# Synchronisation of the tile-order and tile-value matmul results between the tensor and vector engines in the prepare stage

A Trainium2 kernel in raw Bass, reviewed for correctness before it was run.

## The reference

~~~python
import numpy as np
import jax
import jax.numpy as jnp
def _softmax(x, axis=-1):
    return jax.nn.softmax(x, axis=axis)
def _gelu(x):
    return jax.nn.gelu(x, approximate=True)
def _silu(x):
    return jax.nn.silu(x)
def _sigmoid(x):
    return jax.nn.sigmoid(x)
def _layernorm(x, axis=-1, eps=1e-05):
    m = jnp.mean(x, axis=axis, keepdims=True)
    v = jnp.var(x, axis=axis, keepdims=True)
    return (x - m) / jnp.sqrt(v + eps)
def _scatter_add(tgt, idx, src, axis=0):
    return tgt.at[idx].add(src)
def _segment_sum(src, seg, n):
    return jax.ops.segment_sum(src, seg, n)
kernel_name = 'mk_gnn_resnorm_d2_gnn_r8_479746'
def setup_inputs(seed: int=0):
    np.random.seed(seed)
    _w = jnp.asarray
    def _rec_inputs():
        import jax
        import jax.numpy as jnp
        _gk = jax.random.key(seed)
        x = -0.0003713 + 1 * jax.random.normal(jax.random.fold_in(_gk, 1), (6250, 128), jnp.float32)
        _s = jax.random.randint(jax.random.fold_in(_gk, 2), (100000,), 0, 6250, jnp.int32)
        _d = jax.random.randint(jax.random.fold_in(_gk, 3), (100000,), 0, 6250, jnp.int32)
        _loop = jnp.arange(6250, dtype=jnp.int32)
        src = jnp.concatenate([_s, _d, _loop])
        dst = jnp.concatenate([_d, _s, _loop])
        _o = jnp.argsort(dst, stable=True)
        src = src[_o]
        dst = dst[_o]
        edge_attr_128 = -5.16925e-05 + 1.00005 * jax.random.normal(jax.random.fold_in(_gk, 11), (206250, 128), jnp.float32)
        edge_type_8 = jax.random.randint(jax.random.fold_in(_gk, 13), (206250,), 0, 8, jnp.int32)
        return (x, src, dst, edge_attr_128, edge_type_8)
    x, src, dst, edge_attr_128, edge_type_8 = _rec_inputs()
    def _L0_gnn_setup():
        import jax, jax.numpy as jnp
        import numpy as np
        N_ENT = 12500
        def _rgcn_layer(x, W, SW, b, src, dst, rel):
            xt = jnp.einsum('nd,rde->rne', x, W)
            msg = xt[rel, src]
            agg = jax.ops.segment_sum(msg, dst, num_segments=x.shape[0])
            return jax.nn.relu(agg + x @ SW + b)
        key = jax.random.key(seed)
        ks = jax.random.split(key, 8)
        d, R, E = (128, 8, 75000)
        scale = 1.0 / np.sqrt(d)
        return {'entity_emb': jax.random.normal(ks[0], (N_ENT, d), dtype=jnp.float32), 'w1': jax.random.normal(ks[1], (R, d, d), dtype=jnp.float32) * scale, 'sl1': jax.random.normal(ks[2], (d, d), dtype=jnp.float32) * scale, 'b1': jnp.zeros((d,), dtype=jnp.float32), 'w2': jax.random.normal(ks[3], (R, d, d), dtype=jnp.float32) * scale, 'sl2': jax.random.normal(ks[4], (d, d), dtype=jnp.float32) * scale, 'b2': jnp.zeros((d,), dtype=jnp.float32), 'edge_index': jax.random.randint(ks[5], (2, E), 0, N_ENT, dtype=jnp.int64), 'edge_type': jax.random.randint(ks[6], (E,), 0, R, dtype=jnp.int64)}
    _L0_gnn_all = _L0_gnn_setup()
    _L0_gnn_in = {k: v for k, v in _L0_gnn_all.items() if k in ('w1', 'sl1', 'b1', 'w2', 'sl2', 'b2')}
    del _L0_gnn_all
    def _L1_gnn_setup():
        import jax, jax.numpy as jnp
        import numpy as np
        N, E, H, NH, HD = (6250, 100000, 128, 8, 16)
        def _layernorm(x, g, b, eps=1e-05):
            mu = jnp.mean(x, axis=-1, keepdims=True)
            var = jnp.mean(jnp.square(x - mu), axis=-1, keepdims=True)
            return (x - mu) * jax.lax.rsqrt(var + eps) * g + b
        key = jax.random.key(seed)
        ks = jax.random.split(key, 24)
        w = lambda k, shape, s=0.05: jax.random.normal(k, shape, jnp.float32) * s
        return {'x': jax.random.normal(ks[0], (N, H), jnp.float32), 'edge_index': jax.random.randint(ks[1], (2, E), 0, N, dtype=jnp.int64), 'curv': jax.random.normal(ks[2], (E, H), jnp.float32), 'Wq': w(ks[3], (H, H)), 'bq': jnp.zeros((H,), jnp.float32), 'Wk': w(ks[4], (H, H)), 'bk': jnp.zeros((H,), jnp.float32), 'Wv': w(ks[5], (H, H)), 'bv': jnp.zeros((H,), jnp.float32), 'Wo': w(ks[6], (H, H)), 'bo': jnp.zeros((H,), jnp.float32), 'Wc': w(ks[7], (H, NH)), 'bc': jnp.zeros((NH,), jnp.float32), 'W1': w(ks[8], (H, 4 * H)), 'b1': jnp.zeros((4 * H,), jnp.float32), 'W2': w(ks[9], (4 * H, H)), 'b2': jnp.zeros((H,), jnp.float32), 'g1': jnp.ones((H,), jnp.float32), 'be1': jnp.zeros((H,), jnp.float32), 'g2': jnp.ones((H,), jnp.float32), 'be2': jnp.zeros((H,), jnp.float32)}
    _L1_gnn_all = _L1_gnn_setup()
    _L1_gnn_in = {k: v for k, v in _L1_gnn_all.items() if k in ('Wq', 'bq', 'Wk', 'bk', 'Wv', 'bv', 'Wo', 'bo', 'Wc', 'bc', 'W1', 'b1', 'W2', 'b2', 'g1', 'be1', 'g2', 'be2')}
    del _L1_gnn_all
    return {'x': x, 'src': src, 'dst': dst, 'edge_attr_128': edge_attr_128, 'edge_type_8': edge_type_8, 'L0_gnn_w1': _L0_gnn_in['w1'], 'L0_gnn_sl1': _L0_gnn_in['sl1'], 'L0_gnn_b1': _L0_gnn_in['b1'], 'L0_gnn_w2': _L0_gnn_in['w2'], 'L0_gnn_sl2': _L0_gnn_in['sl2'], 'L0_gnn_b2': _L0_gnn_in['b2'], 'L1_gnn_Wq': _L1_gnn_in['Wq'], 'L1_gnn_bq': _L1_gnn_in['bq'], 'L1_gnn_Wk': _L1_gnn_in['Wk'], 'L1_gnn_bk': _L1_gnn_in['bk'], 'L1_gnn_Wv': _L1_gnn_in['Wv'], 'L1_gnn_bv': _L1_gnn_in['bv'], 'L1_gnn_Wo': _L1_gnn_in['Wo'], 'L1_gnn_bo': _L1_gnn_in['bo'], 'L1_gnn_Wc': _L1_gnn_in['Wc'], 'L1_gnn_bc': _L1_gnn_in['bc'], 'L1_gnn_W1': _L1_gnn_in['W1'], 'L1_gnn_b1': _L1_gnn_in['b1'], 'L1_gnn_W2': _L1_gnn_in['W2'], 'L1_gnn_b2': _L1_gnn_in['b2'], 'L1_gnn_g1': _L1_gnn_in['g1'], 'L1_gnn_be1': _L1_gnn_in['be1'], 'L1_gnn_g2': _L1_gnn_in['g2'], 'L1_gnn_be2': _L1_gnn_in['be2']}
def reference(x, src, dst, edge_attr_128, edge_type_8, L0_gnn_w1, L0_gnn_sl1, L0_gnn_b1, L0_gnn_w2, L0_gnn_sl2, L0_gnn_b2, L1_gnn_Wq, L1_gnn_bq, L1_gnn_Wk, L1_gnn_bk, L1_gnn_Wv, L1_gnn_bv, L1_gnn_Wo, L1_gnn_bo, L1_gnn_Wc, L1_gnn_bc, L1_gnn_W1, L1_gnn_b1, L1_gnn_W2, L1_gnn_b2, L1_gnn_g1, L1_gnn_be1, L1_gnn_g2, L1_gnn_be2):
    import jax
    import jax.numpy as jnp
    def _L0_gnn_ref(entity_emb, w1, sl1, b1, w2, sl2, b2, edge_index, edge_type):
        import jax, jax.numpy as jnp
        import numpy as np
        N_ENT = 12500
        def _rgcn_layer(x, W, SW, b, src, dst, rel):
            xt = jnp.einsum('nd,rde->rne', x, W)
            msg = xt[rel, src]
            agg = jax.ops.segment_sum(msg, dst, num_segments=x.shape[0])
            return jax.nn.relu(agg + x @ SW + b)
        src, dst = (edge_index[0], edge_index[1])
        x = _rgcn_layer(entity_emb, w1, sl1, b1, src, dst, edge_type)
        x = _rgcn_layer(x, w2, sl2, b2, src, dst, edge_type)
        return x
    def _L1_gnn_ref(x, edge_index, curv, Wq, bq, Wk, bk, Wv, bv, Wo, bo, Wc, bc, W1, b1, W2, b2, g1, be1, g2, be2):
        import jax, jax.numpy as jnp
        import numpy as np
        N, E, H, NH, HD = (6250, 100000, 128, 8, 16)
        def _layernorm(x, g, b, eps=1e-05):
            mu = jnp.mean(x, axis=-1, keepdims=True)
            var = jnp.mean(jnp.square(x - mu), axis=-1, keepdims=True)
            return (x - mu) * jax.lax.rsqrt(var + eps) * g + b
        num_nodes = x.shape[0]
        src, tgt = (edge_index[0], edge_index[1])
        x_norm = _layernorm(x, g1, be1)
        q = (x_norm @ Wq + bq).reshape(num_nodes, NH, HD)
        k = (x_norm @ Wk + bk).reshape(num_nodes, NH, HD)
        v = (x_norm @ Wv + bv).reshape(num_nodes, NH, HD)
        scores = jnp.einsum('ehd,ehd->eh', q[src], k[tgt]) / np.sqrt(HD).astype(np.float32)
        scores = scores + (curv @ Wc + bc)
        smax = jax.ops.segment_max(scores, tgt, num_segments=num_nodes)
        p = jnp.exp(scores - smax[tgt])
        ssum = jax.ops.segment_sum(p, tgt, num_segments=num_nodes)
        probs = p / ssum[tgt]
        messages = (probs[:, :, None] * v[tgt]).reshape(scores.shape[0], -1)
        out = jnp.zeros_like(x).at[src].add(messages)
        out = out @ Wo + bo
        x = x + out
        x_norm2 = _layernorm(x, g2, be2)
        ffn_out = jax.nn.relu(x_norm2 @ W1 + b1) @ W2 + b2
        return x + ffn_out
    edge_index = jnp.stack([src, dst])
    x = _layernorm(x + _L0_gnn_ref(x, L0_gnn_w1, L0_gnn_sl1, L0_gnn_b1, L0_gnn_w2, L0_gnn_sl2, L0_gnn_b2, edge_index, edge_type_8), axis=-1)
    x = _layernorm(x + _L1_gnn_ref(x, edge_index, edge_attr_128, L1_gnn_Wq, L1_gnn_bq, L1_gnn_Wk, L1_gnn_bk, L1_gnn_Wv, L1_gnn_bv, L1_gnn_Wo, L1_gnn_bo, L1_gnn_Wc, L1_gnn_bc, L1_gnn_W1, L1_gnn_b1, L1_gnn_W2, L1_gnn_b2, L1_gnn_g1, L1_gnn_be1, L1_gnn_g2, L1_gnn_be2), axis=-1)
    return x
_drawn_inputs = setup_inputs
def setup_inputs(seed=0):
    import zlib
    import numpy as np
    out = dict(_drawn_inputs(seed))
    spreads = {'L0_gnn_b1': (0.0, 0.326),
     'L0_gnn_b2': (0.0, 2.0),
     'L1_gnn_bq': (0.0, 2.0),
     'L1_gnn_bk': (0.0, 2.0),
     'L1_gnn_bv': (0.0, 0.1),
     'L1_gnn_bo': (0.0, 0.1),
     'L1_gnn_bc': (0.0, 2.0),
     'L1_gnn_b1': (0.0, 0.1),
     'L1_gnn_b2': (0.0, 0.1),
     'L1_gnn_g1': (1.0, 0.2),
     'L1_gnn_be1': (0.0, 0.51),
     'L1_gnn_g2': (1.0, 0.2),
     'L1_gnn_be2': (0.0, 0.334)}
    factors = {'edge_attr_128': 3.062, 'L1_gnn_Wc': 3.063, 'L1_gnn_Wk': 2.912}
    for name, (base, spread) in spreads.items():
        noise = np.random.default_rng([zlib.crc32(name.encode()), seed]).standard_normal(out[name].shape)
        drawn = base * np.exp(spread * noise) if base else spread * noise
        out[name] = jnp.asarray(drawn.astype(out[name].dtype))
    for name, factor in factors.items():
        out[name] = (out[name] * factor).astype(out[name].dtype)
    return out
~~~

## The kernel before

This version failed with a data race:

~~~text
PsumBankConflict: PSUM bank conflict (core 0): DVE READ(stage1_cnt_ps) and the earlier PE WRITE(stage1_cnt_ps) both use PSUM bank 0, partitions 0-31, and nothing orders them: the earlier instruction is PE instruction #59 and engine DVE is only synchronized with PE instructions through #49. Two engines may not access one 2048-byte PSUM bank within the same 32-partition quadrant at the same time, reads included and whether or not their bytes overlap (here partitions 0-127 on PE and 0-0 on DVE): the bank is one single-ported RAM per partition and the hardware does not arbitrate. On trn2 the NEFF runs to completion and NRT reports TRAINIUM_NC_ERROR_TYPE_PSUM_COLLISION (NRT_EXEC_COMPLETED_WITH_ERR, code 1004), a colliding read can return corrupted data and a colliding Activation or DVE write is mostly dropped; measured for every pairing of a PE write, an Activation read or write and a DVE read or write in one block, clean across quadrants and across banks. Order the two with a semaphore wait, or put them on different banks. (neuron-cc's scheduler fences such pairs, in a pass concourse does not run; Tile serializes the accesses to each PSUM bank.)
Prior Instruction I-421 :  PE Matmult out=[dt.float32@stage1_cnt_ps_set+43:[[512, 128], [1, 3]]] in=[dt.float32@stage1_wval_set:[[3, 49], [1, 3]], dt.float32@big_set+11136:[[23296, 49], [1, 128]]] start_tensor_calc=True stop_tensor_calc=True tile_size=(64, 128) tile_position=(0, 0) 
[cut]
~~~

Parts that the change does not touch are left out, as marked.

~~~python
import concourse.bass as bass
from concourse import mybir
from contextlib import ExitStack
FP32 = mybir.dt.float32
I32 = mybir.dt.int32
I16 = mybir.dt.int16
BF16 = mybir.dt.bfloat16
ALU = mybir.AluOpType
ACT = mybir.ActivationFunctionType
AX = mybir.AxisListType
P = 128
N = 6250
E = 206250
D = 128
R = 8
H = 8
HD = D // H
FF = 4 * D
W = -(-N // P)
BT = 4
BATCHES = -(-W // BT)
NT = BATCHES * BT
NP = NT * P
KC = -(-(E // P + W) // P)
K = KC * P
G = 4
SLOTS = 4
TURNS = K // (SLOTS * G)
GROUPS = K // G
EP = 125
BIG = 1.0e30
PARTS = 8
GP = GROUPS // PARTS
TP = GP * G
SET = 5
PAIRS = SET * GP
LAG = SLOTS
FIRST = GP + LAG
SETS = PARTS * GP
LAST = FIRST + SETS
ROW = D + 4
ELSEWHERE = 65536.0
assert GROUPS % PARTS == 0 and GP % SLOTS == 0 and TP + W - 1 <= PAIRS
EPS = 1e-5
MARKS = 2 * (P + 1) + 3 * P
class Memory:
    def __init__(self, nc, stack, stage):
        self.nc, self.stack, self.stage = nc, stack, stage
        self.sem_stack, self.sems = stack, []
    def sb(self, name, shape, dt=FP32):
        return self.stack.enter_context(self.nc.sbuf_tensor(self.stage + name, shape, dt))
    def ps(self, name, shape, dt=FP32):
        return self.stack.enter_context(self.nc.psum_tensor(self.stage + name, shape, dt))
    def sem(self, name):
        self.sems.append(self.sem_stack.enter_context(self.nc.semaphore(self.stage + name)))
        return self.sems[-1]
def ring_index(pool, sem, value, passed):
    pool.wait_ge(sem, value)
    pool.sem_inc(passed, 1)
def prepare(nc, m, t, src, dst, rel, x, w_all, d):
    ROWS = E // EP
    region = lambda a: t["big"][:, a * K:(a + 1) * K]
    by_tile = lambda a: a.rearrange("p (c e) -> p c e", e=P)
    row_first_i, row_first = m.sb("row_first_i", [EP, 1], I32), m.sb("row_first", [EP, 1])
    limit, begun = m.sb("limit", [EP, W + 1]), m.sb("begun", [EP, W + 1])
    ones = m.sb("ones", [P, W])
    edge, row_of, row_i, inside = (m.sb(n, [W, 2], dt) for n, dt in (
        ("edge", FP32), ("row_of", FP32), ("row_i", I32), ("inside", FP32)))
    probe_i = [region(a)[0:W, 0:ROWS].bitcast(I32) for a in (3, 4)]
    probe = [region(a)[0:W, 0:ROWS] for a in (8, 0)]
    below = region(1)[0:W, 0:ROWS]
    before = t["before"]
    wend, wni = m.sb("wend", [W, 2]), m.sb("wni", [W, 1], I32)
    wn, rank = m.sb("wn", [W, 2]), m.sb("rank", [W, 2])
    size, sized = m.sb("size", [W, 1]), m.sb("sized", [W, W])
    smaller, ranked = m.sb("smaller", [W, W]), m.sb("ranked", [W, W])
    wtile, wval = m.sb("wtile", [W, 2]), m.sb("wval", [W, 3])
    tile_no, hot, started = (region(a)[0:W, :] for a in (5, 6, 7))
    tval = m.sb("tval", [P, KC, 3])
    tno, raw, start, lead, until = (m.sb(n, [P, KC]) for n in ("tno", "raw", "start", "lead", "until"))
    start_i, win_i = (m.sb(n, [P, KC], I32) for n in ("start_i", "win_i"))
    rows_i = [region(a).bitcast(I32) for a in (0, 1, 2)]
    row, source, target, penalty = (by_tile(region(a)) for a in (3, 4, 5, 6))
    valid, key, off, first, last = (by_tile(region(a)) for a in (7, 8, 0, 3, 4))
    ends = m.sb("ends", [P, KC, 2])
    marks = m.sb("marks", [P, KC, MARKS], BF16)
    target16 = m.sb("target16", [P, KC, P], BF16)
    block_i = region(2).bitcast(I32)
    XS, YS = 4, 3
    STEPS = [(n, min(2, W - n)) for n in range(0, W, 2)]
    wrel = m.sb("wrel", [D, R * D])
    xin = [m.sb(f"xin{q}", [P, 2, D]) for q in range(XS)]
    xo = [t["big"][:, 9 * K + q * 2 * R * D:9 * K + (q + 1) * 2 * R * D].rearrange("p (a e) -> p a e", a=2)
          for q in range(YS)]
    HALF = R * D // 2
    cnt_ps = m.ps("cnt_ps", [P, 512])
    tr_ps = [m.ps(f"tr_ps{b}", [P, 512]) for b in range(2)]
    ps_t = m.ps("ps_t", [P, 512])
    ps_x = [m.ps(f"ps_x{b}", [P, 512]) for b in range(4)]
    (s_dst, s_pool, s_v, s_pe, s_tab, s_tab2, s_tr, s_cp, s_tile, s_link, s_w, s_t, s_xts, s_x, s_out) = (
        m.sem("p_" + n) for n in (
            "dst", "const", "vector", "tensor", "table", "table_back", "transposed", "copied", "tile_rows", "link",
            "weights", "x_transposed", "x_kept", "product", "out"))
    s_in = [m.sem(f"p_in{q}") for q in range(XS)]
    s_st = [m.sem(f"p_stored{q}") for q in range(YS)]
    s_rows = t["landed"][0]
    add_landed(t, [(2 + 3 * KC) * 16, 0, 0, 0])
    PROBED, DST_IN, ALL_IN = 32, (2 + KC) * 16, (2 + 3 * KC) * 16
    CH = [(c0, min(G, KC - c0)) for c0 in range(0, KC, G)]
    BEGUN, ROW, WN, SIZED, SMALLER, WVAL, RANKED, TVAL, START, MARKED, NUMBERED = range(1, 12)
    ROW_COUNT, SIZES, FIRSTS, ORDER, TILES = 2, 3, 4, 5, 6
    LATE, LAST = 19, len(STEPS) - 1
    block = m.stack.enter_context(nc.Block())
    @block.sync
    def _(sp):
        with nc.allow_non_contiguous_dma(reason="one word per row"):
            sp.dma_start(row_first_i[:, :], dst.rearrange("(p n) -> p n", p=EP)[:, 0:1]).then_inc(s_dst, 16)
        def load(k):
            n, c = STEPS[k]
            if (n + c) * P <= N:
                sp.dma_start(xin[k % XS][:, 0:c, :], x[n * P:(n + c) * P, :].rearrange("(a p) e -> p a e", p=P))\
                    .then_inc(s_in[k % XS], 16)
            else:
                assert c == 1
                sp.dma_start(xin[k % XS][0:N - n * P, 0, :], x[n * P:N, :]).then_inc(s_in[k % XS], 16)
        load(0)
        sp.dma_start(wrel[:, :].rearrange("d (r e) -> d r e", r=R), w_all.rearrange("r d e -> d r e"))\
            .then_inc(s_w, 16)
        for k in range(1, XS):
            load(k)
        for k, (n, c) in enumerate(STEPS):
            sp.wait_ge(s_out, 2 * (n + c))
            sp.dma_start(d["xt"][n * P:(n + c) * P, :].rearrange("(a p) e -> p a e", p=P), xo[k % YS][:, 0:c, :])\
                .then_inc(s_st[k % YS], 16)
            if k + XS <= LAST:
                sp.wait_ge(s_t, k + 1)
                load(k + XS)
            if k == 9:
                sp.wait_ge(s_v, START)
                with nc.allow_non_contiguous_dma(reason="a few thousand words, once"):
                    sp.dma_start(d["tiles"][0].rearrange("(c p) -> p c", p=P), start_i[:, :]).then_inc(s_tab, 16)
                    sp.dma_start(d["tiles"][1].rearrange("(c p) -> p c", p=P), win_i[:, :]).then_inc(s_tab, 16)
            if k == 13:
                sp.wait_ge(s_tab, 32)
                sp.dma_start(t["first_edge"][:, :], d["tiles"][0:1, :]).then_inc(s_tab2, 16)
                sp.dma_start(t["window"][:, :], d["tiles"][1:2, :]).then_inc(s_tab2, 16)
            if k == LATE:
                sp.wait_ge(s_v, MARKED)
                sp.dma_start(d["targets"].rearrange("(c p e) -> p c e", p=P, e=P), target16[:, :, :])\
                    .then_inc(s_tile, 16)
                sp.dma_start(d["tile_marks"].rearrange("(c p) e -> p c e", p=P), marks[:, :, :]).then_inc(s_tile, 16)
                with nc.allow_non_contiguous_dma(reason="a few thousand words, once"):
                    sp.dma_start(d["keys"].rearrange("(c p e) -> p c e", p=P, e=2), ends[:, :, :])\
                        .then_inc(s_tile, 16)
        for q in range(YS):
            sp.wait_ge(s_st[q], len(STEPS[q::YS]) * 16)
        sp.wait_ge(s_tab2, 32)
        sp.wait_ge(s_tile, 48)
    @block.gpsimd
    def _(pool):
        f = dict(allow_small_or_imprecise_dtypes=True)
        pool.iota(limit[:, :], pattern=[[P, W + 1]], base=0, channel_multiplier=0, **f).then_inc(s_pool, 1)
        pool.memset(ones[:, :], 1.0).then_inc(s_pool, 1)
        pool.memset(t["ident"][:, :], 0.0).then_inc(s_pool, 1)
        pool.memset(before[:, :], 1.0).then_inc(s_pool, 1)
        pool.wait_ge(s_pool, 4)
        pool.affine_select(out=t["ident"][:, :], in_=t["ident"][:, :], compare_op=ALU.not_equal, fill=1.0,
                           base=0, pattern=[[-1, P]], channel_multiplier=1).then_inc(s_pool, 1)
        pool.affine_select(out=before[:, :], in_=before[:, :], compare_op=ALU.is_gt, fill=0.0,
                           base=0, pattern=[[1, P]], channel_multiplier=-1).then_inc(s_pool, 1)
        pool.iota(edge[:, :], pattern=[[P, 2]], base=0, channel_multiplier=P, **f).then_inc(s_pool, 1)
        pool.iota(wval[:, 2:3], pattern=[[0, 1]], base=0, channel_multiplier=P, **f).then_inc(s_pool, 1)
        pool.iota(t["lane"][:, :], pattern=[[0, 1]], base=0, channel_multiplier=1, **f).then_inc(s_pool, 1)
        pool.iota(t["iota"][:, :], pattern=[[1, P]], base=0, channel_multiplier=0, **f).then_inc(s_pool, 1)
        pool.iota(t["iota16"][:, :], pattern=[[1, P]], base=0, channel_multiplier=0, **f).then_inc(s_pool, 1)
        pool.wait_ge(s_v, ROW)
        for j in range(2):
            pool.indirect_dma_start(probe_i[j], None, dst.rearrange("(p n) -> p n", p=EP),
                                    bass.IndirectOffsetOnAxis(ap=row_i[:, j:j + 1], axis=0)).then_inc(s_rows, 16)
        pool.iota(tile_no, pattern=[[1, K]], base=0, channel_multiplier=0, **f).then_inc(s_pool, 1)
        pool.iota(tno[:, :], pattern=[[P * P, KC]], base=0, channel_multiplier=P, **f).then_inc(s_pool, 1)
        pool.memset(t["nodes_a"][:, W * P:NP], 0.0).then_inc(s_pool, 1)
        pool.wait_ge(s_v, START)
        for a, v in ((0, dst), (1, src), (2, rel)):
            for c in range(KC):
                pool.indirect_dma_start(
                    rows_i[a][:, c * P:(c + 1) * P], None, v.rearrange("(e a) -> e a", a=1),
                    bass.IndirectOffsetOnAxis(ap=start_i[:, c:c + 1], axis=0)).then_inc(s_rows, 16)
    EARLY_CONST, CONST = 11, 14
    @block.tensor
    def _(pe):
        pe.wait_ge(s_pool, EARLY_CONST)
        pe.wait_ge(s_v, BEGUN)
        for j in range(2):
            nc.tensor.matmul(cnt_ps[0:W, j:j + 1], begun[:, j:j + W], ones[0:EP, 0:1],
                             start=True, stop=True).then_inc(s_pe, 1)
        def order(k):
            if k == 4:
                pe.wait_ge(s_v, SIZED)
                nc.tensor.matmul(cnt_ps[0:W, 64:64 + W], ones[0:W, :], sized[:, :], start=True, stop=True)\
                    .then_inc(s_pe, 1)
            if k == 5:
                pe.wait_ge(s_v, SMALLER)
                nc.tensor.matmul(cnt_ps[0:W, 2:4], smaller[:, :], wn[:, :], start=True, stop=True).then_inc(s_pe, 1)
            if k == 6:
                pe.wait_ge(s_v, RANKED)
                nc.tensor.matmul(cnt_ps[0:1, 128:128 + W], wval[:, 2:3], ranked[:, :], start=True, stop=True)\
                    .then_inc(s_pe, 1)
                for c in range(KC):
                    done = nc.tensor.matmul(cnt_ps[:, 16 + 3 * c:19 + 3 * c], hot[:, c * P:(c + 1) * P], wval[:, :],
                                            start=True, stop=True)
                done.then_inc(s_pe, 1)
        turned = [0]
        def turn(rows):
            for c0, cn in CH:
                if turned[0] >= 2:
                    pe.wait_ge(s_cp, turned[0] - 1)
                for j in range(cn):
                    done = nc.tensor.transpose(tr_ps[turned[0] % 2][:, j * P:(j + 1) * P], rows[:, c0 + j, :],
                                               t["ident"][:, :])
                done.then_inc(s_tr, 1)
                turned[0] += 1
        pe.wait_ge(s_w, 16)
        for k in range(-1, LAST + 1):
            if k < LAST:
                pe.wait_ge(s_in[(k + 1) % XS], ((k + 1) // XS + 1) * 16)
                if k >= 0:
                    pe.wait_ge(s_xts, k + 1)
                for j in range(STEPS[k + 1][1]):
                    done = nc.tensor.transpose(ps_t[:, j * P:(j + 1) * P], xin[(k + 1) % XS][:, j, :],
                                               t["ident"][:, :])
                done.then_inc(s_t, 1)
            if k >= 0:
                pe.wait_ge(s_xts, k + 1)
                n, c = STEPS[k]
                for j in range(2 * n, 2 * (n + c)):
                    if j >= 4:
                        pe.wait_ge(s_out, j - 3)
                    nc.tensor.matmul(ps_x[j % 4][:, :], t["nodes_a"][:, j // 2 * P:(j // 2 + 1) * P],
                                     wrel[:, j % 2 * HALF:(j % 2 + 1) * HALF], start=True, stop=True).then_inc(s_x, 1)
                order(k)
            if k == LATE:
                pe.wait_ge(s_v, MARKED)
                turn(target)
                turn(penalty)
        pe.wait_ge(s_v, NUMBERED)
        turn(source)
        turn(row)
    @block.scalar
    def _(act):
        turned = [0]
        def keep(name):
            for c0, cn in CH:
                act.wait_ge(s_tr, turned[0] + 1)
                nc.scalar.activation(t[name][:, c0 * P:(c0 + cn) * P], tr_ps[turned[0] % 2][:, 0:cn * P],
                                     ACT.Copy).then_inc(s_cp, 1)
                turned[0] += 1
        for k in range(-1, LAST + 1):
            if k < LAST:
                n, c = STEPS[k + 1]
                act.wait_ge(s_t, k + 2)
                nc.scalar.activation(t["nodes_a"][:, n * P:(n + c) * P], ps_t[:, 0:c * P], ACT.Copy).then_inc(s_xts, 1)
            if k >= 0:
                n, c = STEPS[k]
                if k >= YS:
                    act.wait_ge(s_st[k % YS], k // YS * 16)
                for j in range(2 * n, 2 * (n + c)):
                    act.wait_ge(s_x, j + 1)
                    nc.scalar.activation(xo[k % YS][:, j // 2 - n, j % 2 * HALF:(j % 2 + 1) * HALF],
                                         ps_x[j % 4][:, :], ACT.Copy).then_inc(s_out, 1)
            if k == LATE:
                keep("target")
                keep("penalty")
        keep("source")
        keep("row")
    @block.vector
    def _(v):
        n = [0]
        def link(ins):
            n[0] += 1
            ins.then_inc(s_link, 1)
            v.wait_ge(s_link, n[0])
        v.wait_ge(s_pool, EARLY_CONST)
        v.wait_ge(s_dst, 16)
        link(nc.vector.tensor_copy(row_first[:, :], row_first_i[:, :]))
        nc.vector.tensor_scalar(begun[:, :], limit[:, :], row_first[:, 0:1], None, ALU.is_gt).then_inc(s_v, 1)
        v.wait_ge(s_pe, ROW_COUNT)
        link(nc.vector.tensor_scalar(row_of[:, :], cnt_ps[0:W, 0:2], -1.0, 0.0, ALU.add, ALU.max))
        nc.vector.tensor_copy(row_i[:, :], row_of[:, :]).then_inc(s_v, 1)
        link(nc.vector.memset(wn[:, 1:2], 1.0))
        v.wait_ge(s_rows, PROBED)
        for j in range(2):
            link(nc.vector.tensor_copy(probe[j], probe_i[j]))
        for j in range(2):
            link(nc.vector.tensor_scalar(below, probe[j], edge[:, j:j + 1], 0.0, ALU.is_lt, ALU.add,
                                         accum_out=inside[:, j:j + 1]))
        link(nc.vector.scalar_tensor_tensor(wend[:, :], row_of[:, :], float(ROWS), inside[:, :], ALU.mult, ALU.add))
        link(nc.vector.scalar_tensor_tensor(size[:, :], wend[:, 1:2], float(P - 1), wend[:, 0:1],
                                            ALU.add, ALU.subtract))
        link(nc.vector.tensor_copy(wni[:, :], size[:, :]))
        link(nc.vector.tensor_scalar(wni[:, :], wni[:, :], 7, None, ALU.arith_shift_right))
        nc.vector.tensor_copy(wn[:, 0:1], wni[:, :]).then_inc(s_v, 1)
        v.wait_ge(s_v, WN)
        link(nc.vector.scalar_tensor_tensor(size[:, :], wn[:, 0:1], 64.0, t["lane"][0:W, :], ALU.mult, ALU.add))
        nc.vector.tensor_scalar(sized[:, :], t["ident"][0:W, 0:W], size[:, 0:1], None, ALU.mult).then_inc(s_v, 1)
        v.wait_ge(s_pe, SIZES)
        nc.vector.tensor_scalar(smaller[:, :], cnt_ps[0:W, 64:64 + W], size[:, 0:1], None, ALU.is_gt).then_inc(s_v, 1)
        v.wait_ge(s_pe, FIRSTS)
        link(nc.vector.tensor_copy(rank[:, :], cnt_ps[0:W, 2:4]))
        link(nc.vector.tensor_scalar(wtile[:, 1:2], rank[:, 1:2], W - 1.0, float(K * P), ALU.is_equal, ALU.mult))
        link(nc.vector.tensor_tensor(wtile[:, 1:2], wtile[:, 1:2], wn[:, 0:1], ALU.add))
        link(nc.vector.tensor_tensor(wtile[:, 1:2], wtile[:, 1:2], rank[:, 0:1], ALU.add))
        link(nc.vector.scalar_tensor_tensor(wval[:, 0:1], rank[:, 0:1], -float(P), wend[:, 0:1],
                                            ALU.mult, ALU.add))
        nc.vector.tensor_copy(wval[:, 1:2], wend[:, 1:2]).then_inc(s_v, 1)
        link(nc.vector.tensor_scalar(ranked[:, :], t["iota"][0:W, 0:W], rank[:, 1:2], None, ALU.is_equal))
        v.wait_ge(s_pool, CONST)
        link(nc.vector.tensor_scalar(started, tile_no, rank[:, 0:1], None, ALU.is_ge))
        nc.vector.scalar_tensor_tensor(hot, tile_no, wtile[:, 1:2], started, ALU.is_lt, ALU.mult).then_inc(s_v, 1)
        v.wait_ge(s_pe, ORDER)
        by_half = t["order"][:, :].rearrange("p (w a) -> p w a", a=2)
        for a in range(2):
            link(nc.vector.tensor_scalar(by_half[:, :, a], cnt_ps[0:1, 128:128 + W], float(a * P // 2), None, ALU.add))
        v.wait_ge(s_pe, TILES)
        nc.vector.tensor_copy(tval[:, :, :], cnt_ps[:, 16:16 + 3 * KC].rearrange("p (c v) -> p c v", v=3))\
            .then_inc(s_v, 1)
        v.wait_ge(s_v, TVAL)
        link(nc.vector.tensor_tensor(raw[:, :], tval[:, :, 0], tno[:, :], ALU.add))
        link(nc.vector.tensor_scalar(start[:, :], raw[:, :], float(E - P), None, ALU.min))
        link(nc.vector.tensor_copy(win_i[:, :], tval[:, :, 2]))
        nc.vector.tensor_copy(start_i[:, :], start[:, :]).then_inc(s_v, 1)
        link(nc.vector.tensor_tensor(lead[:, :], raw[:, :], start[:, :], ALU.subtract))
        link(nc.vector.tensor_tensor(until[:, :], tval[:, :, 1], start[:, :], ALU.subtract))
        def over_tiles(a):
            return a.unsqueeze(1).to_broadcast([P, KC, P])
        def over_edges(a):
            return a.unsqueeze(2).to_broadcast([P, KC, P])
        pos = over_tiles(t["iota"][:, :])
        link(nc.vector.tensor_tensor(target, pos, over_edges(lead[:, :]), ALU.is_ge))
        link(nc.vector.tensor_tensor(valid, pos, over_edges(until[:, :]), ALU.is_lt))
        link(nc.vector.tensor_tensor(valid, valid, target, ALU.mult))
        link(nc.vector.tensor_scalar(penalty, valid, BIG, -BIG, ALU.mult, ALU.add))
        starts, goes_on = marks[:, :, 0:P + 1], marks[:, :, P + 1:2 * P + 2]
        own = marks[:, :, 2 * P + 2:MARKS].rearrange("p c (a e) -> p c a e", e=P)
        link(nc.vector.memset(goes_on, 0.0))
        srow, drow, trow = (by_tile(r) for r in (rows_i[1], rows_i[0], rows_i[2]))
        v.wait_ge(s_rows, DST_IN)
        link(nc.vector.tensor_copy(key, drow))
        link(nc.vector.tensor_tensor(target, key, over_edges(tval[:, :, 2]), ALU.subtract))
        link(nc.vector.scalar_tensor_tensor(target, target, 1.0, valid, ALU.add, ALU.mult))
        link(nc.vector.tensor_scalar(target, target, -1.0, None, ALU.add))
        link(nc.vector.tensor_copy(target16[:, :, :], target))
        link(nc.vector.tensor_scalar(off, valid, -2.0 * NP, 2.0 * NP, ALU.mult, ALU.add))
        link(nc.vector.tensor_tensor(first, key, off, ALU.add))
        link(nc.vector.tensor_reduce(ends[:, :, 0], first, AX.X, ALU.min))
        link(nc.vector.scalar_tensor_tensor(last, key, 1.0, valid, ALU.add, ALU.mult))
        link(nc.vector.tensor_scalar(last, last, -1.0, None, ALU.add))
        link(nc.vector.tensor_reduce(ends[:, :, 1], last, AX.X, ALU.max))
        link(nc.vector.tensor_tensor(key, key, over_edges(ends[:, :, 0]), ALU.max))
        link(nc.vector.tensor_tensor(key, key, over_edges(ends[:, :, 1]), ALU.min))
        link(nc.vector.tensor_copy(ends[:, :, :], key[:, :, 0:P:P - 1]))
        link(nc.vector.tensor_tensor(first, key, over_edges(ends[:, :, 0]), ALU.is_equal))
        link(nc.vector.tensor_tensor(last, key, over_edges(ends[:, :, 1]), ALU.is_equal))
        link(nc.vector.tensor_tensor(last, last, first, ALU.is_gt))
        link(nc.vector.tensor_copy(own[:, :, 0, :], first))
        link(nc.vector.tensor_copy(own[:, :, 1, :], last))
        link(nc.vector.tensor_tensor(own[:, :, 2, :], first, last, ALU.is_equal))
        link(nc.vector.tensor_tensor(goes_on[:, :, 1:P], key[:, :, 1:P], key[:, :, 0:P - 1], ALU.is_equal))
        nc.vector.tensor_scalar(starts, goes_on, BIG, -BIG, ALU.mult, ALU.add).then_inc(s_v, 1)
        v.wait_ge(s_rows, ALL_IN)
        link(nc.vector.tensor_copy(source, srow))
        link(nc.vector.tensor_copy(row, trow))
        nc.vector.scalar_tensor_tensor(row, source, float(R), row, ALU.mult, ALU.add).then_inc(s_v, 1)
        v.wait_ge(s_v, NUMBERED)
        v.wait_ge(s_cp, 3 * len(CH))
        link(nc.vector.tensor_copy(block_i, t["source"][:, :]))
        link(nc.vector.tensor_scalar(block_i, block_i, 7, None, ALU.arith_shift_right))
        link(nc.vector.tensor_copy(t["block"][:, :], block_i))
        for q in range(YS):
            v.wait_ge(s_st[q], len(STEPS[q::YS]) * 16)
        link(nc.vector.memset(t["nodes_b"], 0.0))
def batch_rows(table, x, k=0):
    return table[bass.ds(x.at(k) * (BT * P), BT * P), :].rearrange("(a p) e -> p a e", p=P)
def relation_table(nc, m, t, d, w_all, self_w, bias):
    wrel = m.sb("wrel", [D, R * D])
    wself = m.sb("wself", [D, D])
    bcol = m.sb("bcol", [D, 1])
    xts = [m.sb(f"xts{h}", [D, BT * P]) for h in range(2)]
    summed = m.sb("summed", [D, BT * P])
    xo = [t["big"][:, h * BT * R * D:(h + 1) * BT * R * D].rearrange("p (a e) -> p a e", a=BT) for h in range(2)]
    ps_t = m.ps("ps_t", [P, BT * P])
    ps_x = [[m.ps(f"ps_x{half}{b}", [P, 512]) for b in range(2)] for half in range(2)]
    HALF = R * D // 2
    s_w, s_t, s_sum, s_xts, s_keep, s_zero = (
        m.sem(n) for n in ("r_weights", "r_transposed", "r_summed", "r_slot", "r_kept", "r_zeroed"))
    s_x, s_out, s_st = ([m.sem(f"{n}{h}") for h in range(2)] for n in ("r_product", "r_out", "r_stored"))
    block = m.stack.enter_context(nc.Block())
    @block.sync
    def _(sp):
        sp.dma_start(wrel[:, :].rearrange("d (r e) -> d r e", r=R), w_all.rearrange("r d e -> d r e"))\
            .then_inc(s_w, 16)
        sp.dma_start(wself[:, :], self_w).then_inc(s_w, 16)
        with nc.allow_non_contiguous_dma(reason="a bias as a column"):
            sp.dma_start(bcol[:, :], bias.rearrange("(d a) -> d a", a=1)).then_inc(s_w, 16)
        def batch(x):
            if x.live():
                for half in range(2):
                    sp.wait_ge(s_out[half], x.at() * BT + BT)
                sp.dma_start(batch_rows(d["xt"], x), xo[x.slot(0, 2)]).then_inc(s_st[x.slot(0, 2)], 16)
        walk(sp, batch, 2, 0, 2, BATCHES)
        for h in range(2):
            sp.wait_ge(s_st[h], (BATCHES + 1 - h) // 2 * 16)
        sp.wait_ge(s_w, 48)
    @block.tensor
    def _(pe):
        pe.wait_ge(s_w, 48)
        def batch(x):
            if x.live(1):
                if x.live():
                    pe.wait_ge(s_sum, x.at() + 1)
                nc.tensor.matmul(ps_t[:, :], wself[:, :], batch_of(t["nodes_a"], x, 1),
                                 start=True, stop=True).then_inc(s_t, 1)
            if x.live():
                pe.wait_ge(s_xts, x.at() + 1)
                for j in range(BT):
                    for half in range(2):
                        if x.live(-1) or j >= 2:
                            pe.wait_ge(s_out[half], x.at() * BT + j - 1)
                        nc.tensor.matmul(ps_x[half][j % 2][:, :], xts[x.slot(0, 2)][:, j * P:(j + 1) * P],
                                         wrel[:, half * HALF:(half + 1) * HALF], start=True, stop=True)\
                            .then_inc(s_x[half], 1)
        walk(pe, batch, 1, 0, 2, BATCHES)
# ... lines 433 to 527 left out
def aggregate(nc, m, t, d, first, x=None):
# ... lines 529 to 553 left out
    CONST = 1 if first else 3
# ... lines 555 to 591 left out
    def _(pe):
        pe.sem_inc(s_freed, SLOTS)
        pe.wait_ge(s_const, CONST)
        if not first:
            pe.wait_ge(s_link, 1)
            nc.tensor.matmul(ps_first[0:W, 0:PARTS], t["before"][0:W, 0:W], t["part_count"][:, :],
                             start=True, stop=True).then_inc(s_first, 1)
        def group(x):
            if x.live():
# ... lines 601 to 604 left out
                for j in range(G):
                    last = nc.tensor.matmul(ps[h][:, j, :], msg[q][:, j, :], hot[h][:, j, :],
                                            start=True, stop=True)
                last.then_inc(s_freed, 1)
                pe.wait_ge(s_block_hot, x.at() + 1)
# ... lines 610 to 616 left out
                else:
# ... lines 618 to 621 left out
                    nc.tensor.matmul(rank, ones[:, 0:P], base[h][:, :].unsqueeze(1).to_broadcast([W, G, W]),
                                     start=True, stop=False)
                    for j in range(G - 1):
                        nc.tensor.matmul(rank[:, j + 1:G, :], ones16[:, :],
                                         block_hot[h][:, j, :].unsqueeze(1).to_broadcast([P, G - 1 - j, W]),
                                         start=False, stop=False)
                    nc.tensor.matmul(rank, earlier[:, :], block_hot[h][:, :, :], start=False, stop=True)\
                        .then_inc(s_rank, 1)
        walk(pe, group, 0, 0)
# ... lines 631 to 740 left out
def project(nc, m, t, d, self_w, bias, wq, wk, wv, bq, bk, bv, g1, be1):
# ... lines 742 to 769 left out
    STEPS = 7
# ... lines 771 to 801 left out
    def _(pe):
        pe.wait_ge(s_w, 160)
        pe.wait_ge(s_scaled, 2)
        def batch(x):
            if x.live(1):
                if x.live():
                    pe.wait_ge(s_sum, x.at() + 1)
                nc.tensor.matmul(ps_a[:, :], wself[:, :], batch_of(t["nodes_a"], x, 1),
                                 start=True, stop=True).then_inc(s_self, 1)
            if x.live():
                pe.wait_ge(s_norm, x.at() + 1)
# ... lines 813 to 826 left out
            if x.live():
# ... lines 828 to 830 left out
                for j in range(BT):
                    last = nc.tensor.matmul(ps_d[:, j, 0:3 * D], n1t[:, j * P:(j + 1) * P], wqkv[:, :],
                                            start=True, stop=True)
                last.then_inc(s_qkv, 1)
        walk(pe, batch, 1, 0, 2, BATCHES)
# ... lines 836 to 895 left out
def score(nc, m, t, d, curv, wc, bc):
    slots = lambda n, k, shape, dt=FP32: [m.sb(f"{n}{q}", shape, dt) for q in range(k)]
    GH = G * H
# ... lines 899 to 1019 left out
    def _(pe):
        pe.wait_ge(s_w, 16 * (G + 1))
        def group(x):
            if x.live():
# ... lines 1024 to 1028 left out
                for j in range(G):
                    last = nc.tensor.matmul(ps_k[h][:, j * D:(j + 1) * D], of_node[h][:, j * P:(j + 1) * P],
                                            t["nodes_a"][:, bass.ds(w[j], P)], start=True, stop=True)
                last.then_inc(s_k, 1)
            if x.live(-1):
# ... lines 1034 to 1047 left out
            if x.live():
# ... lines 1049 to 1052 left out
                for j in range(G):
                    last = nc.tensor.matmul(ps_s[h][:, j * H:(j + 1) * H], cur_t[h][:, j * P:(j + 1) * P],
                                            wc_sb[:, :], start=True, stop=True)
                last.then_inc(s_s, 1)
        walk(pe, group, 1, 1)
# ... lines 1058 to 1124 left out
def combine(nc, m, t, d):
    L = 2 * K
# ... lines 1127 to 1134 left out
    BEFORE_EXP = 2 * G + 9
    ALL = BEFORE_EXP + 6 + G
# ... lines 1137 to 1185 left out
def scatter(nc, m, t, d):
    slots = lambda n, k, shape, dt=FP32: [m.sb(f"{n}{q}", shape, dt) for q in range(k)]
    GH = G * H
# ... lines 1189 to 1229 left out
    STARTS, HOT, TABLE, CLEAR = SLOTS, SLOTS + 1, SLOTS + 2, SLOTS + 2 + PARTS
    LEAD, REACH = CLEAR + 2, 1 + SLOTS
# ... lines 1232 to 1293 left out
    def _(pool):
        f = dict(allow_small_or_imprecise_dtypes=True)
        pool.iota(pair_no[:, :], pattern=[[1, PAIRS]], base=0, channel_multiplier=0, **f).then_inc(s_const, 1)
        pool.iota(offset[:, :], pattern=[[0, P]], base=int(ELSEWHERE), channel_multiplier=P, **f).then_inc(s_const, 1)
# ... lines 1298 to 1309 left out
    def _(pe):
        pe.sem_inc(s_sum, SLOTS)
        pe.wait_ge(s_val, 16)
        def pairs(x):
            if x.at() == HOT:
                pe.wait_ge(s_pairs, 1)
                nc.tensor.matmul(ps_s[0][0:W, 0:PARTS], t["before"][0:W, 0:W], tiles_in[:, :], start=True, stop=True)\
                    .then_inc(s_edge, 1)
            a = x.at() - TABLE
            if 0 <= a < PARTS:
                pe.wait_ge(s_pairs, 2)
                if a >= 2:
                    pe.wait_ge(s_pair, a - 1)
                nc.tensor.matmul(ps_s[a % 2][:, 0:PAIRS], offset[:, :], begun[:, a, :], start=True, stop=True)
                nc.tensor.matmul(ps_s[a % 2][0:1, 512:512 + PAIRS], ahead[:, a:a + 1], begun[:, a, :],
                                 start=True, stop=True).then_inc(s_edge, 1)
        def group(x):
            if x.fixed():
# ... lines 1328 to 1334 left out
            if x.edge():
# ... lines 1336 to 1340 left out
                for j in range(G):
                    last = nc.tensor.matmul(ps_v[h][:, j * D:(j + 1) * D], of_node[h][:, j * P:(j + 1) * P],
                                            values[:, bass.ds(w[j], P)], start=True, stop=True)
                last.then_inc(s_v, 1)
            if x.sums():
# ... lines 1346 to 1350 left out
                for j in range(SET):
                    last = nc.tensor.matmul(ps_s[h][:, j * P:(j + 1) * P], rows[q][:, j, 0:D], hot[h][:, j, :],
                                            start=True, stop=True)
                last.then_inc(s_sum, 1)
        walk_edges(pe, group, marks, REACH, LEAD)
# ... lines 1356 to 1464 left out
def finish(nc, m, t, d, wo, bo, g2, be2, wf1, bf1, wf2, bf2, out):
    NF = FF // P
# ... lines 1467 to 1526 left out
    def _(pe):
        pe.wait_ge(s_w, 128)
        def batch(x):
# ... lines 1530 to 1545 left out
            if x.live():
                pe.wait_ge(s_n2t, x.at() + 1)
                for c in range(NF):
                    if x.live(-1):
                        pe.wait_ge(s_hid, x.at(-1) * NF + (c + 1))
                    nc.tensor.matmul(ps_f[c][:, :], w1_sb[:, c * P:(c + 1) * P],
                                     n2t.rearrange("p a e -> p (a e)"), start=True, stop=True).then_inc(s_f, 1)
                pe.wait_ge(s_hid, x.at() * NF + NF)
                if x.live(-1):
# ... lines 1555 to 1618 left out
def build(nc, x, src, dst, curv, rel, w1, sl1, b1, w2, sl2, b2, wq, bq, wk, bk, wv, bv, wo, bo, wc, bc,
          wf1, bf1, wf2, bf2, g1, be1, g2, be2, out):
    with ExitStack() as top:
# ... lines 1622 to 1642 left out
        d = {
            "xpad": nc.dram_tensor("xpad", (NP, D), FP32).ap(),
            "tiles": nc.dram_tensor("tiles", (2, K), I32).ap(),
            "xt": nc.dram_tensor("xt", (NP, R * D), FP32).ap(),
            "q": nc.dram_tensor("q", (NP, D), FP32).ap(),
            "v": nc.dram_tensor("v", (NP, D), FP32).ap(),
            "exp": nc.dram_tensor("exp", (K * H, P), FP32).ap(),
            "targets": nc.dram_tensor("targets", (K * P,), BF16).ap(),
            "tile_marks": nc.dram_tensor("tile_marks", (K, MARKS), BF16).ap(),
            "keys": nc.dram_tensor("keys", (K * 2,), FP32).ap(),
            "xl": nc.dram_tensor("xl", (NP, D), FP32).ap(),
            "slots": nc.dram_tensor("slots", (K * P, ROW), FP32).ap(),
# ... lines 1655 to 1666 left out
        stage(prepare, src, dst, rel, x, w1, d)
        stage(aggregate, d, True, x)
        stage(relation_table, d, w2, sl1, b1)
        stage(aggregate, d, False)
# ... lines 1671 to 1675 left out
_INS = ["x", "src", "dst", "edge_attr_128", "edge_type_8",
# ... lines 1677 to 1680 left out
def kernel(**inputs):
# ... lines 1682 to 1687 left out
    for name in _INS:
        a = _np.ascontiguousarray(inputs[name])
        arrays[f"in_{name}_dram"] = a
        args.append(nc.dram_tensor(f"in_{name}_dram", a.shape, _mybir.dt.from_np(a.dtype), kind="ExternalInput").ap())
    args.append(nc.dram_tensor("out_0_dram", (N, D), _mybir.dt.float32, kind="ExternalOutput").ap())
# ... lines 1693 to 1696 left out
~~~

## The change

The prepare stage computes the window order and the per-tile values by small matmuls that all land in one PSUM bank, `cnt_ps`. The change lets the vector engine start reading that bank only when the whole run of matmuls at step 6 is done. One semaphore increment on the last tile matmul now announces both results. The vector engine then takes `tval` first and the `order` table after it, so no read of the bank overlaps a PE write.

~~~diff
--- before.py
+++ after.py
@@ -107,9 +107,9 @@
     add_landed(t, [(2 + 3 * KC) * 16, 0, 0, 0])
     PROBED, DST_IN, ALL_IN = 32, (2 + KC) * 16, (2 + 3 * KC) * 16
     CH = [(c0, min(G, KC - c0)) for c0 in range(0, KC, G)]
     BEGUN, ROW, WN, SIZED, SMALLER, WVAL, RANKED, TVAL, START, MARKED, NUMBERED = range(1, 12)
-    ROW_COUNT, SIZES, FIRSTS, ORDER, TILES = 2, 3, 4, 5, 6
+    ROW_COUNT, SIZES, FIRSTS, TILES = 2, 3, 4, 5
     LATE, LAST = 19, len(STEPS) - 1
     block = m.stack.enter_context(nc.Block())
     @block.sync
     def _(sp):
@@ -203,10 +203,9 @@
                 pe.wait_ge(s_v, SMALLER)
                 nc.tensor.matmul(cnt_ps[0:W, 2:4], smaller[:, :], wn[:, :], start=True, stop=True).then_inc(s_pe, 1)
             if k == 6:
                 pe.wait_ge(s_v, RANKED)
-                nc.tensor.matmul(cnt_ps[0:1, 128:128 + W], wval[:, 2:3], ranked[:, :], start=True, stop=True)\
-                    .then_inc(s_pe, 1)
+                nc.tensor.matmul(cnt_ps[0:1, 128:128 + W], wval[:, 2:3], ranked[:, :], start=True, stop=True)
                 for c in range(KC):
                     done = nc.tensor.matmul(cnt_ps[:, 16 + 3 * c:19 + 3 * c], hot[:, c * P:(c + 1) * P], wval[:, :],
                                             start=True, stop=True)
                 done.then_inc(s_pe, 1)
@@ -316,15 +315,14 @@
         link(nc.vector.tensor_scalar(ranked[:, :], t["iota"][0:W, 0:W], rank[:, 1:2], None, ALU.is_equal))
         v.wait_ge(s_pool, CONST)
         link(nc.vector.tensor_scalar(started, tile_no, rank[:, 0:1], None, ALU.is_ge))
         nc.vector.scalar_tensor_tensor(hot, tile_no, wtile[:, 1:2], started, ALU.is_lt, ALU.mult).then_inc(s_v, 1)
-        v.wait_ge(s_pe, ORDER)
+        v.wait_ge(s_pe, TILES)
+        nc.vector.tensor_copy(tval[:, :, :], cnt_ps[:, 16:16 + 3 * KC].rearrange("p (c v) -> p c v", v=3))\
+            .then_inc(s_v, 1)
         by_half = t["order"][:, :].rearrange("p (w a) -> p w a", a=2)
         for a in range(2):
             link(nc.vector.tensor_scalar(by_half[:, :, a], cnt_ps[0:1, 128:128 + W], float(a * P // 2), None, ALU.add))
-        v.wait_ge(s_pe, TILES)
-        nc.vector.tensor_copy(tval[:, :, :], cnt_ps[:, 16:16 + 3 * KC].rearrange("p (c v) -> p c v", v=3))\
-            .then_inc(s_v, 1)
         v.wait_ge(s_v, TVAL)
         link(nc.vector.tensor_tensor(raw[:, :], tval[:, :, 0], tno[:, :], ALU.add))
         link(nc.vector.tensor_scalar(start[:, :], raw[:, :], float(E - P), None, ALU.min))
         link(nc.vector.tensor_copy(win_i[:, :], tval[:, :, 2]))
~~~

## The check

The check is the build for the chip, then a run in the instruction-level simulator with its race detector on. The run must end, and the outputs must be finite and agree with the reference within bounds. The ways it can end:

A. it passes
B. a data race: two accesses to the same memory (SBUF, PSUM or DRAM) that nothing orders, a PSUM bank conflict among them
C. a semaphore race: a wait that different increments can meet, or an increment or clear that is not ordered with a wait and can change what the wait sees
D. deadlock or hang: instructions wait on each other for ever, whether the build finds the cycle, the simulator stops, or the run times out
E. NaN or inf turns up in an output or on the way
F. wrong values: finite, but they differ from the reference by more than the check allows
G. a read of memory that was never written or still holds another tile's data, or an access out of bounds
H. the build refuses the kernel: no space, an operand or instruction that the hardware rules do not allow, or a check of the builder such as low-precision accumulation
I. the chip stops the program with an error

## The review, before the run

**The bank at issue.** `cnt_ps` is `[P, 512]` fp32, exactly one 2 KiB bank. Previously DVE was released by the order matmul and read row 0 while PE was still writing the 13 tile matmuls into the same bank. The PSUM page calls this a collision even for disjoint columns.

Each write/read pair in the new code:
- Row counts: two matmuls raise `s_pe` to 2. `row_of` is read after `ROW_COUNT`, and the read is linked.
- Sizes, columns 64 to 112: PE waits `SIZED` (4), which follows the linked `row_of` read. `smaller` reads after `SIZES` (3).
- Ranks, columns 2:4: PE waits `SMALLER` (5), the increment of the reading instruction itself. `rank` is read after `FIRSTS` (4).
- Order and tiles: PE waits `RANKED` (7), past the linked `rank` read. The order matmul has no increment; the last tile matmul raises `s_pe` to 5. DVE waits `TILES`, now 5, before both `tval` and `by_half`.

PE matmuls complete in program order, so an increment on the last one covers the order matmul. Nothing writes `cnt_ps` after that, so the two late DVE reads have no partner. `tval` and the `by_half` reads share an engine and only read the bank.

**Counts.** `s_pe`: 2 + 1 + 1 + 1 = 5, matching the renumbered constants; no use of `ORDER` remains in `prepare`. `s_v` is unchanged: begun 1, row_i 2, wn 3, sized 4, smaller 5, wval 6, hot 7, tval 8, start_i 9, starts 10, row 11. Moving the `tval` copy earlier keeps it eighth, and `v.wait_ge(s_v, TVAL)` still precedes `raw`. `s_pool` reaches 14, which is `CONST`.

**Deadlock.** PE at `k == 6` needs only `RANKED`, which needs the probes and constants, not `TILES`. SP waits for `START` at step 9, after it has issued `load(7)` at step 3, so PE can reach step 6. No cycle is added.

**Reuse of `big`.** `hot` is region 6 and becomes `penalty`. DVE writes `penalty` only after `TILES`, when PE has finished reading `hot`. `started` (region 7) becomes `valid` after `hot` is complete. `tile_no` (region 5) becomes `target` on the same engine after the read. `xo` starts at 9K and ends at 21120, inside the row width of 23296.

**Other banks in this stage.**
- `ps_t` alternates through `s_t` and `s_xts`.
- `ps_x[j % 4]` is rewritten after `s_out` reaches j − 3.
- `tr_ps` is rewritten after `s_cp` reaches turned − 1.
- Total banks: 1 + 2 + 1 + 4 = 8.

**Values and initialisation.** Shapes and operands are the same. The order row and all 128 × 39 tile values are written before they are read. Every matmul in this bank is start and stop, so clearing written-bits loses no sum. `order` is not read in this stage, so its delay does not matter.

**Least trusted place.** Within the stage it is `v.wait_ge(s_rows, DST_IN)`. The 13 destination gathers share `s_rows` with 26 later gathers that Pool may already have issued, so on paper later partial increments could help reach 240. The DMA page warns about this pattern. It was there before, but it lies past the point where DVE stopped, so that failure does not clear it.

Beyond that, bank use in the omitted parts of later stages cannot be closed. The visible pieces follow a safe pattern. Scatter puts its second product at column 512, the next bank, and increments once on the last matmul. `ps_d` is indexed per j, with one increment after all four. `relation_table` waits for the read of two products earlier before each reuse. `ps_s` in score uses 32 columns; its declaration is not shown.

Chances: A 65%, B 16%, C 6%, D 2%, E 1%, F 5%, G 2%, H 2%, I 1%.

Forecast: A

## The result

The version failed with a semaphore race.

~~~text
SemaphoreRace: DVE (I-1104) waits for semaphore $100 landed0 >= 240, which can be met by Pool (I-194) (incremented it to 48), Pool (I-197) (incremented it to 64), Pool (I-200) (incremented it to 80), Pool (I-203) (incremented it to 96), Pool (I-206) (incremented it to 112), Pool (I-209) (incremented it to 128), Pool (I-212) (incremented it to 144), Pool (I-215) (incremented it to 160), Pool (I-218) (incremented it to 176), Pool (I-221) (incremented it to 192), Pool (I-224) (incremented it to 208), Pool (I-227) (incremented it to 224), Pool (I-230) (incremented it to 240) and also by Pool (I-239) (incremented it to 288), Pool (I-242) (incremented it to 304), Pool (I-245) (incremented it to 320), Pool (I-248) (incremented it to 336), Pool (I-251) (incremented it to 352), Pool (I-254) (incremented it to 368), Pool (I-257) (incremented it to 384), Pool (I-260) (incremented it to 400), Pool (I-263) (incremented it to 416), Pool (I-266) (incremented it to 432), Pool (I-269) (incremented it to 448), Pool (I-272) (incremented it to 464), Pool (I-275) (incremented it to 480): on hardware the wait may pass after either.
~~~

## The repair

A later version passed the same check. Against the failing version:

~~~diff
--- before.py
+++ after.py
@@ -97,21 +97,20 @@
     tr_ps = [m.ps(f"tr_ps{b}", [P, 512]) for b in range(2)]
     ps_t = m.ps("ps_t", [P, 512])
     ps_x = [m.ps(f"ps_x{b}", [P, 512]) for b in range(4)]
     (s_dst, s_pool, s_v, s_pe, s_tab, s_tab2, s_tr, s_cp, s_tile, s_link, s_w, s_t, s_xts, s_x, s_out) = (
         m.sem("p_" + n) for n in (
             "dst", "const", "vector", "tensor", "table", "table_back", "transposed", "copied", "tile_rows", "link",
             "weights", "x_transposed", "x_kept", "product", "out"))
     s_in = [m.sem(f"p_in{q}") for q in range(XS)]
     s_st = [m.sem(f"p_stored{q}") for q in range(YS)]
-    s_rows = t["landed"][0]
-    add_landed(t, [(2 + 3 * KC) * 16, 0, 0, 0])
-    PROBED, DST_IN, ALL_IN = 32, (2 + KC) * 16, (2 + 3 * KC) * 16
+    s_probe, s_dst_in, s_src_in, s_rel_in = t["landed"]
+    add_landed(t, [2 * 16, KC * 16, KC * 16, KC * 16])
     CH = [(c0, min(G, KC - c0)) for c0 in range(0, KC, G)]
     BEGUN, ROW, WN, SIZED, SMALLER, WVAL, RANKED, TVAL, START, MARKED, NUMBERED = range(1, 12)
     ROW_COUNT, SIZES, FIRSTS, TILES = 2, 3, 4, 5
     LATE, LAST = 19, len(STEPS) - 1
     block = m.stack.enter_context(nc.Block())
     @block.sync
     def _(sp):
         with nc.allow_non_contiguous_dma(reason="one word per row"):
             sp.dma_start(row_first_i[:, :], dst.rearrange("(p n) -> p n", p=EP)[:, 0:1]).then_inc(s_dst, 16)
@@ -170,28 +169,28 @@
                            base=0, pattern=[[1, P]], channel_multiplier=-1).then_inc(s_pool, 1)
         pool.iota(edge[:, :], pattern=[[P, 2]], base=0, channel_multiplier=P, **f).then_inc(s_pool, 1)
         pool.iota(wval[:, 2:3], pattern=[[0, 1]], base=0, channel_multiplier=P, **f).then_inc(s_pool, 1)
         pool.iota(t["lane"][:, :], pattern=[[0, 1]], base=0, channel_multiplier=1, **f).then_inc(s_pool, 1)
         pool.iota(t["iota"][:, :], pattern=[[1, P]], base=0, channel_multiplier=0, **f).then_inc(s_pool, 1)
         pool.iota(t["iota16"][:, :], pattern=[[1, P]], base=0, channel_multiplier=0, **f).then_inc(s_pool, 1)
         pool.wait_ge(s_v, ROW)
         for j in range(2):
             pool.indirect_dma_start(probe_i[j], None, dst.rearrange("(p n) -> p n", p=EP),
-                                    bass.IndirectOffsetOnAxis(ap=row_i[:, j:j + 1], axis=0)).then_inc(s_rows, 16)
+                                    bass.IndirectOffsetOnAxis(ap=row_i[:, j:j + 1], axis=0)).then_inc(s_probe, 16)
         pool.iota(tile_no, pattern=[[1, K]], base=0, channel_multiplier=0, **f).then_inc(s_pool, 1)
         pool.iota(tno[:, :], pattern=[[P * P, KC]], base=0, channel_multiplier=P, **f).then_inc(s_pool, 1)
         pool.memset(t["nodes_a"][:, W * P:NP], 0.0).then_inc(s_pool, 1)
         pool.wait_ge(s_v, START)
-        for a, v in ((0, dst), (1, src), (2, rel)):
+        for a, v, landed in ((0, dst, s_dst_in), (1, src, s_src_in), (2, rel, s_rel_in)):
             for c in range(KC):
                 pool.indirect_dma_start(
                     rows_i[a][:, c * P:(c + 1) * P], None, v.rearrange("(e a) -> e a", a=1),
-                    bass.IndirectOffsetOnAxis(ap=start_i[:, c:c + 1], axis=0)).then_inc(s_rows, 16)
+                    bass.IndirectOffsetOnAxis(ap=start_i[:, c:c + 1], axis=0)).then_inc(landed, 16)
     EARLY_CONST, CONST = 11, 14
     @block.tensor
     def _(pe):
         pe.wait_ge(s_pool, EARLY_CONST)
         pe.wait_ge(s_v, BEGUN)
         for j in range(2):
             nc.tensor.matmul(cnt_ps[0:W, j:j + 1], begun[:, j:j + W], ones[0:EP, 0:1],
                              start=True, stop=True).then_inc(s_pe, 1)
         def order(k):
@@ -281,19 +280,19 @@
             v.wait_ge(s_link, n[0])
         v.wait_ge(s_pool, EARLY_CONST)
         v.wait_ge(s_dst, 16)
         link(nc.vector.tensor_copy(row_first[:, :], row_first_i[:, :]))
         nc.vector.tensor_scalar(begun[:, :], limit[:, :], row_first[:, 0:1], None, ALU.is_gt).then_inc(s_v, 1)
         v.wait_ge(s_pe, ROW_COUNT)
         link(nc.vector.tensor_scalar(row_of[:, :], cnt_ps[0:W, 0:2], -1.0, 0.0, ALU.add, ALU.max))
         nc.vector.tensor_copy(row_i[:, :], row_of[:, :]).then_inc(s_v, 1)
         link(nc.vector.memset(wn[:, 1:2], 1.0))
-        v.wait_ge(s_rows, PROBED)
+        v.wait_ge(s_probe, 2 * 16)
         for j in range(2):
             link(nc.vector.tensor_copy(probe[j], probe_i[j]))
         for j in range(2):
             link(nc.vector.tensor_scalar(below, probe[j], edge[:, j:j + 1], 0.0, ALU.is_lt, ALU.add,
                                          accum_out=inside[:, j:j + 1]))
         link(nc.vector.scalar_tensor_tensor(wend[:, :], row_of[:, :], float(ROWS), inside[:, :], ALU.mult, ALU.add))
         link(nc.vector.scalar_tensor_tensor(size[:, :], wend[:, 1:2], float(P - 1), wend[:, 0:1],
                                             ALU.add, ALU.subtract))
         link(nc.vector.tensor_copy(wni[:, :], size[:, :]))
@@ -336,19 +335,19 @@
         pos = over_tiles(t["iota"][:, :])
         link(nc.vector.tensor_tensor(target, pos, over_edges(lead[:, :]), ALU.is_ge))
         link(nc.vector.tensor_tensor(valid, pos, over_edges(until[:, :]), ALU.is_lt))
         link(nc.vector.tensor_tensor(valid, valid, target, ALU.mult))
         link(nc.vector.tensor_scalar(penalty, valid, BIG, -BIG, ALU.mult, ALU.add))
         starts, goes_on = marks[:, :, 0:P + 1], marks[:, :, P + 1:2 * P + 2]
         own = marks[:, :, 2 * P + 2:MARKS].rearrange("p c (a e) -> p c a e", e=P)
         link(nc.vector.memset(goes_on, 0.0))
         srow, drow, trow = (by_tile(r) for r in (rows_i[1], rows_i[0], rows_i[2]))
-        v.wait_ge(s_rows, DST_IN)
+        v.wait_ge(s_dst_in, KC * 16)
         link(nc.vector.tensor_copy(key, drow))
         link(nc.vector.tensor_tensor(target, key, over_edges(tval[:, :, 2]), ALU.subtract))
         link(nc.vector.scalar_tensor_tensor(target, target, 1.0, valid, ALU.add, ALU.mult))
         link(nc.vector.tensor_scalar(target, target, -1.0, None, ALU.add))
         link(nc.vector.tensor_copy(target16[:, :, :], target))
         link(nc.vector.tensor_scalar(off, valid, -2.0 * NP, 2.0 * NP, ALU.mult, ALU.add))
         link(nc.vector.tensor_tensor(first, key, off, ALU.add))
         link(nc.vector.tensor_reduce(ends[:, :, 0], first, AX.X, ALU.min))
         link(nc.vector.scalar_tensor_tensor(last, key, 1.0, valid, ALU.add, ALU.mult))
@@ -359,20 +358,21 @@
         link(nc.vector.tensor_copy(ends[:, :, :], key[:, :, 0:P:P - 1]))
         link(nc.vector.tensor_tensor(first, key, over_edges(ends[:, :, 0]), ALU.is_equal))
         link(nc.vector.tensor_tensor(last, key, over_edges(ends[:, :, 1]), ALU.is_equal))
         link(nc.vector.tensor_tensor(last, last, first, ALU.is_gt))
         link(nc.vector.tensor_copy(own[:, :, 0, :], first))
         link(nc.vector.tensor_copy(own[:, :, 1, :], last))
         link(nc.vector.tensor_tensor(own[:, :, 2, :], first, last, ALU.is_equal))
         link(nc.vector.tensor_tensor(goes_on[:, :, 1:P], key[:, :, 1:P], key[:, :, 0:P - 1], ALU.is_equal))
         nc.vector.tensor_scalar(starts, goes_on, BIG, -BIG, ALU.mult, ALU.add).then_inc(s_v, 1)
-        v.wait_ge(s_rows, ALL_IN)
+        v.wait_ge(s_src_in, KC * 16)
         link(nc.vector.tensor_copy(source, srow))
+        v.wait_ge(s_rel_in, KC * 16)
         link(nc.vector.tensor_copy(row, trow))
         nc.vector.scalar_tensor_tensor(row, source, float(R), row, ALU.mult, ALU.add).then_inc(s_v, 1)
         v.wait_ge(s_v, NUMBERED)
         v.wait_ge(s_cp, 3 * len(CH))
         link(nc.vector.tensor_copy(block_i, t["source"][:, :]))
         link(nc.vector.tensor_scalar(block_i, block_i, 7, None, ALU.arith_shift_right))
         link(nc.vector.tensor_copy(t["block"][:, :], block_i))
         for q in range(YS):
             v.wait_ge(s_st[q], len(STEPS[q::YS]) * 16)
~~~

## Why

**The lines.** In `prepare`, one semaphore counts every gather on the Pool queue: `s_rows = t["landed"][0]`. After `pool.wait_ge(s_v, START)`, the loop `for a, v in ((0, dst), (1, src), (2, rel)):` issues KC gathers for each array, each ending in `.then_inc(s_rows, 16)`. No wait stands inside or between the three passes. DVE then reads the destination rows after `v.wait_ge(s_rows, DST_IN)`.

**The arithmetic.**
- E // P is 1611 and W is 49, so KC = ceil(1660 / 128) = 13. `DST_IN` is (2 + 13) · 16 = 240.
- The two probes bring the count to 32. They are complete by then: Pool starts the gathers only after `START`, and DVE raises `START` after `v.wait_ge(s_rows, PROBED)`.
- The wait therefore needs 208 more. The 13 destination gathers supply exactly that, but 39 gathers can be in flight, and any thirteen full increments give the same sum.

**The message.** It lists two sets that meet the wait.
- The n-th gather takes the count to 32 + 16n. I-194 (48) is n = 1 and I-230 (240) is n = 13, so the first set is the 13 destination gathers.
- I-239 (288) is n = 16, the third source gather. I-275 (480) is n = 28, the second relation gather. That second set also has 13 members, 208 in all, and none of them loads `dst`.

When the wait passes, nothing proves that `drow` has landed before `link(nc.vector.tensor_copy(key, drow))` reads it.

**The other two waits on this semaphore.** `PROBED` is safe because only the probes can have been issued by then. `ALL_IN` is 656, the full total, so no subset meets it. Only the middle threshold is ambiguous.

**The repair.** These lines remove the fault:
- `s_probe, s_dst_in, s_src_in, s_rel_in = t["landed"]`
- the loop's `.then_inc(landed, 16)`
- `v.wait_ge(s_dst_in, KC * 16)`

Only the 13 destination gathers raise `s_dst_in` within the stage, and 208 is all they can give. The wait now means that all of them have landed. This cures the ordering and does not merely silence the check. `add_landed(t, [2 * 16, KC * 16, KC * 16, KC * 16])` keeps the stated totals in step with the new use of the four semaphores; its body is not shown.

Two parts of the repair go further than this fault needs. By the code, the probes could stay with the destination gathers. The source and relation gathers could share one semaphore with a wait for 26 · 16 = 416. That smaller form is not run. Separate source and relation waits also let `source` be copied before the relation rows are in.

**The reviewed change.** It did not create this fault: its diff leaves the shared semaphore and the 240 threshold as they were. The `cnt_ps` reordering is kept by the repair, and the repaired version passed, so it did clear the bank conflict.

**Not settled.** The message does not say why the second set begins at 288 and leaves out 256 and 272. The run does not show whether stale data was actually read.

## On a chip

Yes, it can do harm on a chip. The Trainium skill's DMA page says a DMA's 16 increments arrive engine by engine, and reports stale words on trn2 when two DMAs in flight shared one semaphore. By the code, `key` could then take unlanded words, and a late gather could also overwrite `off`, which reuses region 0; no chip run of this kernel is shown.

## The review in hindsight

The review found the cause and chose another letter. It quoted `v.wait_ge(s_rows, DST_IN)` as the least trusted place in the stage, counted 13 destination gathers and 26 later ones on one semaphore, gave the threshold 240, and recalled the warning on the DMA page. It even noted that the earlier failure "does not clear it", since DVE had stopped before that wait.

The step that went wrong is the weight given to this: "on paper later partial increments could help reach 240", followed by 6% for C. Calling it a matter of paper gave it little weight, although the review itself said that Pool may already have issued the later gathers. The review quoted no line that orders them, and there is none: the loop over `dst`, `src` and `rel` issues all 39 gathers after a single wait on `START`.

Adding up full increments would have shown that the count cannot tell the gathers apart. After the probes the wait needs 13 · 16, and the 26 later gathers add up to 26 · 16. The check includes a race detector and names semaphore races as failures, so an open suspicion of exactly that kind should have decided the forecast.

The analysis of the changed lines was right: the renumbered `s_pe` counts, the place of `TVAL`, and the end of the bank conflict all hold in the version that passed.

## What to carry to other kernels

When several DMAs in flight share one semaphore and nothing orders the later ones after the earlier, a wait for less than the total of all that may have been issued does not say which of them landed. For each such threshold, count what is in flight and ask whether another mix of increments, partial ones of a DMA included, reaches the same sum; if it does, give each group that is awaited separately its own semaphore and wait for that group's full total. When a change removes the first failure, check the waits beyond the point where the earlier run stopped as if they were new.
